# A change to a kernel

A Trainium2 kernel in raw Bass. Each change is traced through the code before it is run; then its result is given, and at the end why.

## The inputs

From the reference program:

~~~python
kernel_name = 'mk_flamingo_gated_d1_seqx_r2_81eb84'
~~~

The reference program's inputs, by name, type and shape:

~~~text
x: float32 [8, 512, 512]
ctx_1024: float32 [8, 512, 512]
g_xattn: float32 [1]
g_ffn: float32 [1]
L0_xattn_Wq_c: float32 [512, 512]
L0_xattn_bq_c: float32 [512]
L0_xattn_Wk_s: float32 [512, 512]
L0_xattn_bk_s: float32 [512]
L0_xattn_Wv_s: float32 [512, 512]
L0_xattn_bv_s: float32 [512]
L0_xattn_Wq_s: float32 [512, 512]
L0_xattn_bq_s: float32 [512]
L0_xattn_Wk_c: float32 [512, 512]
L0_xattn_bk_c: float32 [512]
L0_xattn_Wv_c: float32 [512, 512]
L0_xattn_bv_c: float32 [512]
L0_xattn_Wg: float32 [512, 1024]
L0_xattn_bg: float32 [512]
L0_ffn_router_w: float32 [512, 8]
L0_ffn_router_b: float32 [8]
L0_ffn_expert_w: float32 [8, 512, 512]
L0_ffn_expert_b: float32 [8, 512]
~~~

## The kernel

This version passes the check below. Parts that the changes do not touch are left out, as marked.

~~~python
from contextlib import ExitStack
import concourse.bass as bass
from concourse import mybir
from concourse.alu_op_type import AluOpType as ALU
F32 = mybir.dt.float32
F32R = mybir.dt.float32r
BF16 = mybir.dt.bfloat16
I32 = mybir.dt.int32
ACT = mybir.ActivationFunctionType
AX = mybir.AxisListType.X
P = 128
B, L, H, E = 8, 512, 512, 8
C = H // P
T = L // P
N = B * L
SCALE = float(H) ** -0.5
EPS = 1e-5
HI, LO = 0, 1
# ... lines 19 to 21 left out
EARLY = 20
ROWS, NORMED, PAIR, BIAS, BANK, OUT = 6, 3, 3, 7, 4, 4
LOADS = 4
# ... lines 25 to 30 left out
WG_S, A_X, A_C, CT, XT, WV_S, WV_C, WG_C, PAIRS = range(9)
# ... lines 32 to 39 left out
def gated_attention_and_experts(nc, x, ctx_in, g_xattn, g_ffn, Wq_c, bq_c, Wk_s, bk_s, bv_s,
# ... lines 41 to 45 left out
    x1_dram = nc.dram_tensor("x1_rows", (N + 1, ROWX), F32, kind="Internal").ap()
    x1_early = nc.dram_tensor("x1_rows_early", (N - L, ROWX), F32, kind="Internal").ap()
    list_dram = nc.dram_tensor("token_lists", (SLOTS, LINE), I32, kind="Internal").ap()
    with ExitStack() as top:
        def sb(name, shape, dt=F32):
            return top.enter_context(nc.sbuf_tensor(name, shape, dt))
        k = Shared()
        with ExitStack() as scope:
            k.slot_as_f32 = [scope.enter_context(nc.sbuf_tensor(f"slot{i}_as_f32", [P, 2, C, H], F32)) for i in range(9)]
# ... lines 55 to 58 left out
        k.u_row = sb("u_row", [P, 2, H])
        k.u_const = sb("u_const", [P, 2])
        k.c_col = sb("c_col", [P, 2, C])
# ... lines 62 to 70 left out
        k.minus_half = sb("minus_half", [P, 1])
# ... lines 72 to 79 left out
        k.mm_bank, k.tr_bank, k.u_bank = (
            [top.enter_context(nc.psum_tensor(f"{name}{i}", [P, 512], F32)) for i in range(n)]
            for name, n in (("mm", 2), ("tr", 2), ("u", C)))
        weights = weights_part(nc, top, k, x1_dram, list_dram,
# ... lines 84 to 91 left out
        with nc.Block(no_gpsimd_drain=True) as block:
# ... lines 93 to 105 left out
            def _(pe):
                attention.tensor(pe, weights.tensor(pe), experts.tensor(pe))
def product(pe, bank, lhsT, rhs, start=True, stop=True, before=lambda c: None):
    n = 0
    for c in range(C):
        before(c)
        for a, b in PASSES:
            last = pe.matmul(bank, lhsT(a, c), rhs(b, c), start=start and n == 0,
                             stop=stop and n == C * len(PASSES) - 1)
            n += 1
    return last
def await_count(engine, carrier, semaphore, count):
    engine.wait_ge(semaphore, count)
# ... lines 119 to 128 stand in the diff
    digits = [int(x) for x in name[len(kind):]]
    return kind, 0, digits[0] if len(digits) == 2 else 0, digits[-1]
# ... lines 131 to 137 stand in the diff
    def on_desk(n, rows=P):
        place[0] += n
        return desk[0:rows, HI].rearrange("p c h -> p (c h)")[:, place[0] - n:place[0]]
    folded = [[desk[:, LO, 2 * d + i] for i in range(2)] for d in range(2)]
    b_rows, b_cols, ones = on_desk(P, 7 * C), on_desk(4 * C), on_desk(P)
# ... lines 143 to 150 left out
    raw = [[k.slot_as_f32[WG_C][:, 0], k.slot_as_f32[WG_C][:, 1]],
           [k.slot_as_f32[CT][:, HI], k.slot_as_f32[CT][:, LO]]]
    pair = [[arena[:, WG_S], arena[:, PAIRS]], [arena[:, WG_S], arena[:, WV_C]]]
    raw_loaded, raw_loaded_2 = [sem(f"raw_loaded{c}") for c in range(C)], sem("raw_loaded_of_2")
    b_loaded, small_loaded, filled, drams_filled = sem("b_loaded"), sem("small_loaded"), sem("filled"), sem("drams_filled")
    consts, scalars_ready = sem("consts"), sem("scalars_ready")
# ... lines 157 to 163 stand in the diff
    VECTORS = ("bk_s", "bq_c", "bk_c", "bq_s", "bv_s", "bv_c", "bg")
    SMALL = 16 * 5
    def column(d, n, c):
        return b_cols[:, C * (2 * d + n) + c:C * (2 * d + n) + c + 1]
    def folded_so_far(d, n, c):
        return c + 1 if d == 0 else C + 2 * c + n + 1
    def sync(sp):
        def load_first(c):
            for i, name in enumerate(("Wq_c", "Wk_s")):
                sp.dma_start(raw[0][i][:, c], w[name][c * P:(c + 1) * P, :]).then_inc(raw_loaded[c], 16)
        def load_second():
            for i, name in enumerate(("Wq_s", "Wk_c")):
                sp.dma_start(raw[1][i], w[name].rearrange("(c p) h -> p c h", p=P)).then_inc(raw_loaded_2, 16)
# ... lines 177 to 186 left out
    def scalar(act):
# ... lines 188 to 192 left out
        def run(step):
            kind, _, d, i = step
            if kind == "B":
                act.wait_ge(b_tr, 1)
                act.activation(b_cols, b_bank[:, 0:4 * C], ACT.Copy)
                act.activation(k.bv_col[:].rearrange("p d c -> p (d c)"), b_bank[:, 4 * C:6 * C], ACT.Copy)
                act.activation(k.bg_half[:], b_bank[:, 6 * C:7 * C], ACT.Copy, scale=0.5).then_inc(b_ready, 1)
            elif kind == "W":
# ... lines 201 to 204 left out
                for n in range(2):
                    act.activation(pair[d][n][:, HI, i], raw[d][n][:, i], ACT.Copy).then_inc(nat_hi, 1)
                if d == 0 and i == 0:
                    load_vectors(FIRST_VECTORS, len(VECTORS))
# ... lines 209 to 214 stand in the diff
                    act.wait_ge(fold_read, 3)
                    act.wait_ge(router_split, 2 * PARTS - 1)
                act.wait_ge(group_mm, evicted[0])
                act.activation(arena[:, A_X + d, HI, i], bank[i][:], ACT.Copy).then_inc(group_hi, 1)
# ... lines 219 to 225 left out
    def gpsimd(pool):
        done = [0]
        def then(ins):
            done[0] += 1
            ins.then_inc(pool_chain, 1)
            pool.wait_ge(pool_chain, done[0])
# ... lines 232 to 237 left out
        pool.memset(k.minus_half[:], -0.5)
# ... lines 239 to 244 left out
        then(pool.iota(list_i, pattern=[[N, E]], base=0, channel_multiplier=0))
        pool.tensor_copy(k.rank_of_e[:], rank_i)
        pool.tensor_copy(k.tile_no[:], tile_i)
        pool.tensor_copy(k.list_start[:], list_i)
        pool.tensor_copy(k.list_end[:], list_i).then_inc(consts, 1)
# ... lines 250 to 256 stand in the diff
        return run, lists_filled
    def vector(dve):
        links = [0]
        def then(ins):
            links[0] += 1
            ins.then_inc(dve_links, 1)
            dve.wait_ge(dve_links, links[0])
# ... lines 264 to 273 left out
        def run(step):
            kind, _, d, i = step
            if kind == "BC":
                dve.wait_ge(b_ready, 1)
                by_direction = b_cols.rearrange("p (d i c) -> p d i c", d=2, i=2)
# ... lines 279 to 284 stand in the diff
            elif kind == "SC":
                for n in range(d + 1):
                    if i == 0:
                        ins = dve.tensor_scalar(folded[d][n], raw[d][n][:, i], column(d, n, i), None, ALU.mult)
                    else:
                        dve.wait_ge(folded_up, folded_so_far(d, n, i - 1))
                        ins = dve.scalar_tensor_tensor(folded[d][n], raw[d][n][:, i], column(d, n, i), folded[d][n],
                                                       ALU.mult, ALU.add)
                    ins.then_inc(folded_up, 1)
            elif kind == "W":
                for n in range(2):
# ... lines 296 to 312 stand in the diff
            elif kind in ("AE", "AL"):
                dve.wait_ge(group_hi, C * d + i + 1)
                dve.tensor_tensor(arena[:, A_X + d, LO, i], bank[i][:], f32(arena[:, A_X + d, HI, i]),
                                  ALU.subtract).then_inc(group_lo, 1)
        return run
    def tensor(pe):
        def first_matrix(i, ms):
            for n, (a, b) in enumerate(((HI, HI), (LO, HI), (HI, LO))):
# ... lines 321 to 324 left out
                for m in ms:
                    last = pe.matmul(bank[m][:], pair[0][0][:, a, i, m * P:(m + 1) * P], pair[0][1][:, b, i],
                                     start=i == 0 and n == 0, stop=i == C - 1 and n == len(PASSES) - 1)
                    if i == C - 1 and n == len(PASSES) - 1:
                        last.then_inc(group_mm, 1)
        def run(step):
# ... lines 331 to 335 left out
            elif kind == "AC":
                first_matrix(i, range(C) if i < C - 1 else range(C // 2))
            elif kind == "AD":
                first_matrix(i, range(C // 2, C))
            elif kind == "A":
# ... lines 341 to 355 stand in the diff
                    pe.wait_ge(fold_read, i)
                    if at == 1:
                        for m in range(C):
                            pe.matmul(column_bank[i][:, m:m + 1], folded[1][1][:, m * P:(m + 1) * P], ones[:, 0:1],
                                      start=True, stop=True)
                    if at == 0:
                        pe.matmul(column_bank[i][:, 2 * C:2 * C + E], ones, router_sum, start=True, stop=True)
                    pe.matmul(column_bank[i][:, C:C + 1], ones, b_const[:, at:at + 1], start=True, stop=True)
                    last = pe.matmul(row_bank[:], ones, folded[at][0], start=True, stop=True)
                last.then_inc(fold_mm, 1)
            elif kind == "WARM":
# ... lines 367 to 371 left out
    part.nat_lo, part.folded_up, part.fold_read, part.drams_filled = nat_lo, folded_up, fold_read, drams_filled
    part.group_mm, part.group_lo, part.router_split = group_mm, group_lo, router_split
    part.first_stats = first_stats
    return part
def steps_of_a_batch(first, last):
    def one(kind, rel, d, i):
        return [(kind, rel, d, i)]
    cur = lambda kind, d, i: one(kind, 0, d, i)
    prev = (lambda kind, i: one(kind, -1, 0, i)) if not first else (lambda kind, i: [])
    nxt = (lambda kind, i: one(kind, 1, 0, i)) if not last else (lambda kind, i: [])
# ... lines 382 to 389 stand in the diff
        s = prev("XR", 0) + prev("XR", 1) + cur("Q", 0, 0) + prev("XR", 2) + cur("Q", 0, 1) + prev("XR", 3)
        s += cur("Q", 0, 2) + prev("M", 0) + prev("M", 1) + prev("MX", 0) + prev("MX", 1) + prev("NT", 0) + prev("BS", 0)
        s += cur("Q", 0, 3) + prev("NT", 1) + prev("BS", 1) + prev("M", 2) + prev("M", 3)
        s += cur("S", 0, 0) + prev("NR", 0) + cur("S", 0, 1) + prev("MX", 2)
        s += cur("S", 0, 2) + prev("MX", 3) + prev("NR", 1) + cur("S", 0, 3) + prev("LG", 0) + cur("NP", 0, 3)
    opened = (lambda names: [step_of(name) for name in names.split()]) if first else (lambda names: [])
# ... lines 396 to 446 left out
def attention_part(nc, scope, top, k, x_rows, c_rows, x_columns, ctx_columns, x1_dram, x1_early, list_dram, expert_w,
                   late_weights, weights):
    arena, ident, ones_bf, before_bf = k.arena, k.ident, k.ones_bf, k.before_bf
    u_row, u_const, c_col, bv_col = k.u_row, k.u_const, k.c_col, k.bv_col
    bg_half, tanh_g, router_parts = k.bg_half, k.tanh_g, k.router_parts
    rank_of_e, list_end = k.rank_of_e, k.list_end
    minus_half, token_ids, in_tile = k.minus_half, k.token_ids, k.in_tile
# ... lines 454 to 456 left out
    def sem(name):
        return top.enter_context(nc.semaphore(name))
# ... lines 459 to 488 left out
    mm_bank, tr_bank, u_bank = k.mm_bank, k.tr_bank, k.u_bank
# ... lines 490 to 498 left out
    q_lo, v_lo, u_lo, pt_lo, ct_lo, xt_lo = (sem(n) for n in ("q_lo", "v_lo", "u_lo", "pt_lo", "ct_lo", "xt_lo"))
    neg_top_ready, exp_done, probs_ready = sem("neg_top_ready"), sem("exp_done"), sem("probs_ready")
    tanh_done, kept_ready, nd_ready, nd_used, mix_done = (
        sem(n) for n in ("tanh_done", "kept_ready", "nd_ready", "nd_used", "mix_done"))
    nt_first, nt_rest, nt_second, nt_third = (sem(n) for n in ("nt_first", "nt_rest", "nt_second", "nt_third"))
    x1_done, x1_stats, x1t_done = sem("x1_done"), sem("x1_stats"), sem("x1t_done")
    x_scaled, x1_scaled = sem("x_scaled"), sem("x1_scaled")
    x_stats, x_normed, x_dotted, c_dotted = sem("x_stats"), sem("x_normed"), sem("x_dotted"), sem("c_dotted")
    shifted, l_exp_done, one_hot_ready, ranks_read, slots_ready, gate_ready = (
        sem(n) for n in ("shifted", "l_exp_done", "one_hot_ready", "ranks_read", "slots_ready", "gate_ready"))
# ... lines 509 to 519 left out
    def per_dir(b, d, i):
        return 8 * b + 4 * d + i + 1
# ... lines 522 to 541 left out
        return in_tile[:, place_of("C", b, t), 0:H]
# ... lines 543 to 575 left out
    def load_expert(engine, n):
        place = EXPERT_ORDER[n]
        if place in (A_X, A_C, CT):
            engine.wait_ge(q_mm, per_dir(B - 1, 0 if place == A_X else 1, C - 1))
        elif place in (WV_S, WV_C, XT):
            engine.wait_ge(v_mm, per_dir(B - 1, 0 if place == WV_S else 1, T - 1))
        elif place == PAIRS:
            engine.wait_ge(u_mm, per_dir(B - 1, 1, C - 1))
# ... lines 584 to 589 left out
    def tr_bank_of(step):
        kind, rel, d, i = step
        if kind == "XT" and rel == 0 and i == T - 1:
            return mm_bank[1]
        if kind == "M" or kind == "XT" and rel == 0:
            return tr_bank[i % 2]
        return tr_bank[0 if kind in ("PT", "RK") else 1]
    IN_MM = ("Q", "V", "S", "G")
# ... lines 598 to 604 stand in the diff
                return tr_bank_of(("LG", rel, d, i))
            if kind == "MX":
                return tr_bank_of(("M", rel, d, i))
            if kind == "GS":
                return gate_bank[i]
            if kind in IN_TR:
# ... lines 611 to 616 stand in the diff
        kind, rel, d, i = step
        if kind == "Q":
            pe.wait_ge(q_lo, per_dir(b + rel, d, i))
        elif kind == "V":
            pe.wait_ge(v_lo, per_dir(b + rel, d, i))
        elif kind == "S":
            pe.wait_ge(exp_done, per_dir(b + rel, d, i))
        elif kind == "PT":
            pe.wait_ge(pt_lo, per_dir(b + rel, d, i))
        elif kind in ("G", "GS"):
            pe.wait_ge(tanh_done, per_batch(b + rel, i))
        elif kind == "XT":
            pe.wait_ge(xt_lo, per_batch(b + rel, i))
        elif kind == "M":
            pe.wait_ge(x1_done, per_batch(b + rel, i))
        elif kind == "LG":
            pe.wait_ge(lg_read, b + rel + 1)
        elif kind == "RK":
            pe.wait_ge(ranks_read, b + rel + 1)
    def sync(sp, weights_run, experts_run):
# ... lines 637 to 649 left out
        def load_residual(b):
            await_count(sp, waits_passed_sp, u_mm, per_dir(b, 1, C - 1))
            sp.dma_start(k.slot_as_f32[PAIRS][:, LO], x_columns[bass.ds(b, 1)].rearrange("o (c p) l -> p (o c) l", p=P)
                         ).then_inc(res_loaded[0], 16)
        def store_x1(b, t, last=False):
# ... lines 655 to 658 left out
        def store_stats(b, last=False):
# ... lines 660 to 669 left out
        def load_columns_of_c(b, first=False):
            if first:
                sp.wait_ge(weights.group_mm, C)
            else:
                await_count(sp, waits_passed_sp, q_mm, per_dir(b - 1, 1, C - 1))
            to = k.slot_as_f32[PAIRS if first else CT][:, LO]
            sp.dma_start(to, ctx_columns[bass.ds(b, 1)].rearrange("o (c p) l -> p (o c) l", p=P)).then_inc(ct_loaded, 16)
        def load_late(n):
            place, w = LATE[n], late_weights[n]
            if place == WG_C:
                sp.wait_ge(weights.nat_lo, 2 * C)
                sp.wait_ge(weights.fold_read, 1)
            elif place in (WV_C, WG_S):
                sp.wait_ge(weights.group_mm, 2 * C)
            sp.dma_start(k.slot_as_f32[place][:, LO], w.rearrange("(c p) o -> p c o", p=P)).then_inc(wt_loaded[n], 16)
        def load_next(b, first=False):
# ... lines 686 to 728 left out
        load_columns_of_c(0, first=True)
# ... lines 730 to 735 left out
        load_next(1, first=True)
# ... lines 737 to 766 left out
        for step in steps_after():
# ... lines 768 to 770 left out
            elif kind == "MX":
                store_x1(B - 1, i, last=True)
            elif kind == "RK":
                store_stats(B - 1, last=True)
    def tensor(pe, weights_run, experts_run):
        weights_group_lo, weights_router_split = weights.group_lo, weights.router_split
        held = {"mm0": None, "mm1": None, "tr0": None, "tr1": None}
        products = [0]
        def take(b, step, before_loop):
# ... lines 780 to 785 stand in the diff
                products[0] += 1
            if held[name]:
                ago, prev = held[name]
                wait_readers(pe, b - (before_loop - ago), prev)
            held[name] = before_loop, step
            return bank
        turn = [0]
        def transposes(bank, block_of):
            for n in range(4):
                last = pe.transpose(bank[:, tile(n)], block_of(n), ident[:])
            return last
        def run(b, steps):
            here = turn[0]
            for step in steps:
                kind, rel, d, i = step
                bb = b + rel
                if kind in IN_MM + IN_TR:
                    bank = take(b, step, here)
                elif kind in ("GC", "GS"):
                    bank = gate_bank[i]
# ... lines 806 to 813 stand in the diff
                            )).then_inc(q_mm, 1)
                elif kind == "V":
                    if here == 0 and i == 0:
# ... lines 817 to 819 left out
                elif kind == "S":
                    if d == 0 and i == 0:
                        pe.wait_ge(ct_lo, 4 * b + 4)
                    product(pe, bank[:], lambda a, c: q_pair[:, a, c, tile(i)],
                            lambda p, c: arena[:, keys_of(d), p, c],
                            before=lambda c: pe.wait_ge(q_lo, per_dir(b, d, c)) if i == 0 else None
                            ).then_inc(s_mm, 1)
                elif kind == "PT":
                    if i == 0:
                        if here == 0 and d == 0:
                            pe.wait_ge(weights.fold_read, 3)
                        pe.wait_ge(probs_ready, per_dir(b, d, 3))
                    transposes(bank, lambda n: probs[:, n, tile(i)]).then_inc(pt_tr, 1)
                elif kind == "U":
# ... lines 834 to 839 left out
                    pe.wait_ge(pt_lo, per_dir(b, d, i))
                    pe.wait_ge(v_lo, per_dir(b, d, i))
                    for m in range(C):
                        for n, (a, p) in enumerate(PASSES):
                            last = pe.matmul(u_bank[m][:], v_pair[:, i % 2, a, tile(m)], pt_pair[:, i % 2, p],
                                             start=i == 0 and n == 0, stop=i == T - 1 and n == 2)
                        if i == T - 1:
                            last.then_inc(u_mm, 1)
                elif kind == "G":
                    def attended_is_there(d):
                        return lambda c: pe.wait_ge(u_lo, per_dir(b, d, c)) if i == 0 else None
# ... lines 851 to 857 left out
                elif kind == "GC":
                    name = ("mm0", "mm1", "tr0", "tr1")[i]
                    ago, before = held[name]
                    wait_readers(pe, b - (here - ago), before)
                    held[name] = here, ("GS", rel, d, i)
                    last = product(pe, bank[:], lambda a, c: arena[:, WG_C, a, c, tile(i)],
                                   lambda p, c: c2s_pair[:, p, c], stop=False)
                    if i == T - 1:
                        last.then_inc(gc_mm, 1)
                elif kind == "GS":
                    product(pe, bank[:], lambda a, c: arena[:, WG_S, a, c, tile(i)],
                            lambda p, c: q_pair[:, p, c], start=False,
                            before=lambda c: pe.wait_ge(u_lo, per_dir(b, 1, c)) if i == 0 else None
                            ).then_inc(g_mm, 1)
                elif kind == "XT":
                    pe.wait_ge(x_normed, per_batch(bb, i))
# ... lines 874 to 878 left out
                elif kind == "LG":
                    bank = take(b, step, here) if i == 0 else tr_bank_of(step)
                    pe.wait_ge(nt_third, per_batch(bb, i))
                    if i == 0 and here < 2:
                        pe.wait_ge(weights_router_split, 2 * PARTS - 1)
                    for t in range(T):
                        for part in range(PARTS):
                            n, to = PARTS - part, PARTS * E * t
                            last = pe.matmul(bank[:, to:to + n * E], part_of_x1t(bb, i, part)[:, tile(t)],
                                             router_parts[:, i, 0:n].rearrange("p n e -> p (n e)"),
                                             start=i == t == part == 0,
# ... lines 890 to 895 stand in the diff
                elif kind == "RK":
                    pe.wait_ge(one_hot_ready, bb + 1)
                    for t in range(T):
# ... lines 899 to 902 left out
                    for s in range(T):
                        last = pe.matmul(bank[:, T * E:(T + 1) * E], ones_bf[:], one_hot[:, s],
                                         start=s == 0, stop=s == T - 1)
                    last.then_inc(rk_mm, 1)
# ... lines 907 to 912 left out
        for step in steps_after():
# ... lines 914 to 917 left out
    def scalar(act, weights_run, experts_run):
        banks = Banks()
        run_weights, fill_lists, lists_filled = weights_run
        def run(b, steps, first=False):
            for kind, rel, d, i in steps:
                bb = b + rel
                bank = banks.take((kind, rel, d, i))
                if kind == "Q":
                    act.wait_ge(q_mm, per_dir(b, d, i))
                    if first and d == 0 and i == 0:
                        act.wait_ge(weights.fold_read, 1)
                    act.activation(q_pair[:, HI, i], bank[:], ACT.Identity,
                                   bias=c_col[:, d, i:i + 1]).then_inc(q_hi, 1)
                elif kind == "V":
                    act.wait_ge(v_mm, per_dir(b, d, i))
                    act.activation(v_pair[:, i % 2, HI], bank[:], ACT.Copy).then_inc(v_hi, 1)
                elif kind == "S":
                    if d == 0 and i == 0 and not first:
                        act.wait_ge(x1t_done, 4 * b)
                    act.wait_ge(neg_top_ready, per_dir(b, d, i))
                    act.activation(probs[:, i], bank[:], ACT.Exp, bias=neg_top[:, d, i:i + 1], scale=SCALE,
                                   accum_out=p_sum[:, d, i:i + 1]).then_inc(exp_done, 1)
                elif kind == "PT":
                    act.wait_ge(pt_tr, per_dir(b, d, i))
                    act.activation(pt_pair[:, i % 2, HI], bank[:], ACT.Copy).then_inc(pt_hi, 1)
                elif kind == "U" and i == T - 1:
# ... lines 944 to 946 left out
                    for m in range(C):
                        act.wait_ge(u_mm, per_dir(b, d, m))
# ... lines 949 to 968 left out
                elif kind == "XT":
                    act.wait_ge(xt_tr, per_batch(bb, i))
                    act.activation(arena[:, XT, HI, :, tile(i)], bank[:].rearrange("p (c t) -> p c t", c=C),
                                   ACT.Copy).then_inc(xt_hi, 1)
                elif kind == "CT":
                    act.wait_ge(ct_loaded, 16 * (bb + 1))
                    if first and rel == 0 and i == 0:
                        act.wait_ge(weights.nat_lo, 4 * C)
                        act.wait_ge(weights.folded_up, 3 * C)
                    act.activation(arena[:, CT, HI, i], columns_of_c(bb, i), ACT.Copy).then_inc(ct_hi, 1)
                elif kind in ("WT", "WH"):
                    if C <= i < C + FILLS:
                        fill_lists(i - C)
                    if LATE[i // C] == WG_C and i % C == 0:
# ... lines 983 to 989 stand in the diff
                                   scale=stat[:, 2:3]).then_inc(x_normed, 1)
                elif kind == "MX":
                    act.wait_ge(m_tr, per_batch(bb, i))
# ... lines 993 to 999 left out
                    act.activation(x1_of(bb, i), bank[:], ACT.Copy).then_inc(x1_done, 1)
                elif kind == "NT":
# ... lines 1002 to 1004 left out
                    act.activation(part_of_x1t(bb, i, 0), x1t_of(bb, i), ACT.Copy).then_inc(nt_first, 1)
                elif kind == "NR":
                    act.wait_ge(nt_rest, per_batch(bb, i))
                    act.activation(part_of_x1t(bb, i, 1), rest_of(bb, i), ACT.Copy).then_inc(nt_second, 1)
# ... lines 1009 to 1013 left out
                elif kind == "EX":
                    e, c = expert_chunk(i)
                    act.wait_ge(ex_loaded[i // C + (1 if i >= E * C - C // 2 else 0)], 16)
                    act.activation(arena[:, e, HI, c], k.slot_as_f32[e][:, LO, c], ACT.Copy).then_inc(ex_hi, 1)
                elif kind in WEIGHTS_STEPS:
                    run_weights((kind, rel, d, i))
# ... lines 1020 to 1025 stand in the diff
        for step in steps_after():
            if step[0] in EXPERTS_STEPS:
                experts_run(step[0], step[3])
            else:
                run(B - 1, [step])
    def vector(dve, weights_run, experts_run):
        banks = Banks()
        chain = {"base": 0, "n": 0}
        def then(ins):
            chain["n"] += 1
            ins.then_inc(dve_chain, 1)
            dve.wait_ge(dve_chain, chain["base"] + chain["n"])
# ... lines 1038 to 1040 left out
        def normalise_rows(b, d, i):
            dve.wait_ge(exp_done, per_dir(b, d, i))
            then(dve.reciprocal(p_sum[:, d, i:i + 1], p_sum[:, d, i:i + 1]))
            dve.tensor_scalar(probs[:, i], probs[:, i], p_sum[:, d, i:i + 1], None,
                              ALU.mult).then_inc(probs_ready, 1)
        def low(to, bank, hi, bias=None):
# ... lines 1047 to 1049 left out
        def run(b, steps, here_first=False):
            for kind, rel, d, i in steps:
                bb = b + rel
                bank = banks.take((kind, rel, d, i))
                if kind == "Q":
                    dve.wait_ge(q_hi, per_dir(b, d, i))
                    low(q_pair[:, LO, i], bank[:], q_pair[:, HI, i], c_col[:, d, i:i + 1]).then_inc(q_lo, 1)
                elif kind == "V":
                    dve.wait_ge(v_hi, per_dir(b, d, i))
                    low(v_pair[:, i % 2, LO], bank[:], v_pair[:, i % 2, HI]).then_inc(v_lo, 1)
                elif kind == "S":
# ... lines 1061 to 1066 left out
                    dve.wait_ge(s_mm, per_dir(b, d, i))
# ... lines 1068 to 1076 left out
                elif kind == "PT":
                    dve.wait_ge(pt_hi, per_dir(b, d, i))
                    low(pt_pair[:, i % 2, LO], bank[:], pt_pair[:, i % 2, HI]).then_inc(pt_lo, 1)
                elif kind == "U" and i == T - 1:
                    to = c2s_pair if d == 0 else q_pair
                    for m in range(C):
                        dve.wait_ge(u_hi, per_dir(b, d, m))
                        low(to[:, LO, m], u_bank[m][:], to[:, HI, m], bv_col[:, d, m:m + 1]).then_inc(u_lo, 1)
                elif kind in ("G", "GS"):
# ... lines 1086 to 1088 left out
                    dve.scalar_tensor_tensor(mix, mix, 1.0, u_bank[i][:], ALU.subtract, ALU.mult).then_inc(nd_used, 1)
                    dve.wait_ge(nd_used, per_batch(b, i))
                    dve.scalar_tensor_tensor(mix, mix, -0.5, kept[i], ALU.mult, ALU.add).then_inc(mix_done, 1)
                elif kind == "ND":
                    dve.wait_ge(kept_ready, per_batch(b, i))
                    dve.scalar_tensor_tensor(u_bank[i][:], u_bank[i][:], bv_col[:, 1, i:i + 1], kept[i],
                                             ALU.add, ALU.subtract).then_inc(nd_ready, 1)
# ... lines 1096 to 1106 left out
                elif kind == "XS":
                    x_is_loaded(dve, bb, i)
                    if not (isinstance(bb, int) and bb == 0):
                        dve.wait_ge(x_normed, per_batch(bb, i) - 2)
                    bn_ready(dve.bn_stats(bn_x[:], x_of(bb, i)))
                    aggregated = dve.bn_aggr(x_stat_of(bb, i)[:, 0:2], bn_x[:])
                    if here_first and rel == 0:
                        then(aggregated)
                        var, rstd = (x_stat_of(bb, i)[:, n:n + 1] for n in (1, 2))
                        dve.tensor_scalar(rstd, var, EPS, None, ALU.add).then_inc(x_stats, 1)
# ... lines 1117 to 1124 stand in the diff
                elif kind == "XD":
                    dve.wait_ge(x_normed, per_batch(bb, i))
                    dve.tensor_tensor_reduce(out=junk[:], in0=x_of(bb, i), in1=u_row[:, 0], scale=SCALE,
                                             scalar=u_const[:, 0:1], op0=ALU.mult, op1=ALU.add,
                                             accum_out=row_next[:, 0, i:i + 1]).then_inc(x_dotted, 1)
                    dve.wait_ge(x_dotted, per_batch(bb, i))
                elif kind == "CD":
                    buf = place_of("C", bb, i)
                    dve.wait_ge(in_loaded[buf], loads_of("C", bb, i))
                    dve.tensor_tensor_reduce(out=junk[:], in0=c_of(bb, i), in1=u_row[:, 1], scale=SCALE,
                                             scalar=u_const[:, 1:2], op0=ALU.mult, op1=ALU.add,
                                             accum_out=(row_const if here_first and rel == 0 else row_next)[:, 1, i:i + 1]
                                             ).then_inc(c_dotted, 1)
                    dve.wait_ge(c_dotted, per_batch(bb, i))
                elif kind == "XR":
# ... lines 1140 to 1145 left out
                    dve.scalar_tensor_tensor(x1t_of(bb, i), probs[:, i], tanh_g[:, 0:1], residual_of(bb, i),
                                             ALU.mult, ALU.add).then_inc(x1t_done, 1)
# ... lines 1148 to 1169 left out
                elif kind == "EX":
                    e, c = expert_chunk(i)
                    dve.wait_ge(ex_hi, i + 1)
                    raw = k.slot_as_f32[e][:, LO, c]
                    dve.tensor_tensor(arena[:, e, LO, c], raw, f32(arena[:, e, HI, c]), ALU.subtract).then_inc(ex_lo, 1)
# ... lines 1175 to 1193 left out
                elif kind == "RK":
                    dve.wait_ge(rk_mm, bb + 1)
                    then(dve.tensor_tensor(l_pick[:], bank[:, 0:T * E].rearrange("p (t e) -> p t e", t=T),
                                           list_end[:].unsqueeze(1).to_broadcast([P, T, E]), ALU.add))
                    dve.tensor_tensor(list_end[:], list_end[:], bank[:, T * E:(T + 1) * E],
                                      ALU.add).then_inc(ranks_read, 1)
                    then(dve.tensor_tensor(l_pick[:], l_pick[:], one_hot[:], ALU.mult))
# ... lines 1201 to 1204 left out
                    then(dve.reduce_sum(l_max[:], l_exp[:], axis=AX))
                    then(dve.reciprocal(l_max[:], l_max[:]))
                    dve.tensor_scalar(stats[:, :, 3], l_max[:], tanh_g[:, 1:2], None,
# ... lines 1208 to 1213 stand in the diff
            chain["base"] = (b - 1) * DVE_LINKS + done
            run(b, steps_of_a_batch(False, False))
        assert chain["n"] == DVE_LINKS, chain["n"]
        chain.update(base=done + (B - 2) * DVE_LINKS, n=0)
        run(B - 1, steps_of_a_batch(False, True))
        for step in steps_after():
# ... lines 1220 to 1223 left out
    def gpsimd(pool, weights_run, experts_run):
        chain = {"base": 0, "n": 0}
        def then(ins):
            chain["n"] += 1
            ins.then_inc(pool_chain, 1)
            await_count(pool, waits_passed, pool_chain, chain["base"] + chain["n"])
        def deviation(stat):
            mean, var, rstd = stat[:, 0:1], stat[:, 1:2], stat[:, 2:3]
            then(pool.tensor_scalar(rstd, var, EPS, None, ALU.add))
            then(pool.tensor_tensor(rstd, rstd, minus_half[:], ALU.pow))
            return pool.tensor_scalar(var, mean, rstd, -1.0, ALU.mult, ALU.mult)
# ... lines 1235 to 1238 left out
        def run(b, steps, after=False):
            for kind, rel, d, i in steps:
                bb = b + rel
                if kind == "XS":
# ... lines 1243 to 1249 stand in the diff
                    await_count(pool, waits_passed, x1_stats, per_batch(bb, i))
                    deviation(stats[:, i]).then_inc(x1_scaled, 1)
                elif kind == "RK":
# ... lines 1253 to 1258 left out
                elif kind == "ID":
                    await_count(pool, waits_passed, listed, 16 * T * (bb + 1))
                    pool.tensor_scalar(token_ids[:], token_ids[:], float(L), None, ALU.add).then_inc(ids_ready, 1)
# ... lines 1262 to 1277 left out
        for step in steps_after():
# ... lines 1279 to 1291 left out
    part.mm_bank, part.u_bank = mm_bank, u_bank
# ... lines 1293 to 1295 left out
def experts_part(nc, top, k, x1_dram, x1_early, list_dram, out_rows, expert_b, attention):
    ident, list_start, list_end, tile_no = k.ident, k.list_start, k.list_end, k.tile_no
    weights = k.arena[:, 1:1 + E]
    def sem(name):
        return top.enter_context(nc.semaphore(name))
# ... lines 1301 to 1323 left out
    tr_bank, y_bank = attention.mm_bank, attention.u_bank
# ... lines 1325 to 1330 left out
        sem(n) for n in ("rows_normed", "rows_transposed", "rows_hi", "rows_lo", "expert_mm", "bias_added", "y_ready"))
    chain_s = sem("e_chain")
    def sync(sp):
# ... lines 1334 to 1337 left out
        def load_late_idx(group):
            first = EARLY + LOADS * group
# ... lines 1340 to 1424 left out
    def scalar(act):
# ... lines 1426 to 1436 left out
        def high(n):
            act.wait_ge(e_tr, n + 1)
            act.activation(n_pair[n % PAIR][:, HI], tr_bank[n % 2][:].rearrange("p (c t) -> p c t", c=C),
                           ACT.Copy).then_inc(e_hi, 1)
# ... lines 1441 to 1452 left out
    def vector(dve):
        links = [0]
        def then(ins):
            links[0] += 1
            ins.then_inc(chain_s, 1)
            dve.wait_ge(chain_s, links[0])
# ... lines 1459 to 1478 left out
        def starts_of(first, n):
# ... lines 1480 to 1485 left out
            dve.tensor_copy(start_i[:, first:first + n], t_of).then_inc(starts_ready, 1)
            then(dve.tensor_scalar(e_of, e_of, E - 1.0, None, ALU.min))
            dve.tensor_copy(expert_i[:, first:first + n], e_of).then_inc(experts_ready, 1)
# ... lines 1489 to 1518 left out
        def add_bias(n):
# ... lines 1520 to 1522 left out
            dve.scalar_tensor_tensor(rest, rest, rows[:, H + 3:H + 4], rows[:, 0:H],
                                     ALU.mult, ALU.add).then_inc(e_biased, 1)
        def finish(n):
# ... lines 1526 to 1529 left out
            dve.scalar_tensor_tensor(y[n % OUT], y_bank[n % BANK][:], row[n % ROWS][:, H + 3:H + 4], bias[n % BIAS],
                                     ALU.mult, ALU.add).then_inc(e_out, 1)
# ... lines 1532 to 1542 left out
    def tensor(pe):
        def transpose_rows(n):
# ... lines 1545 to 1549 left out
            for c in range(C):
                last = pe.transpose(tr_bank[n % 2][:, c * P:(c + 1) * P], normed[n % NORMED][:, c * P:(c + 1) * P],
                                    ident[:])
            last.then_inc(e_tr, 1)
# ... lines 1554 to 1592 left out
        args.append(nc.dram_tensor(name, a.shape, _mybir.dt.from_np(a.dtype), kind="ExternalInput").ap())
# ... lines 1594 to 1597 left out
~~~

## The check

Each version is built for the chip and then run in the instruction-level simulator with its race detector on. The run must end, and the outputs must be finite and agree with the reference within bounds. A version can fail by a data race, a semaphore race, a deadlock, NaN or inf, wrong values, a read of memory that it has not written, or a refusal by the build. The simulator fills memory that was never written with NaN and refuses most reads of bytes that still belong to an earlier tile. The race detector takes semaphore waits and drains, with what follows from them, as order. Queue order serves between TensorE's matmuls and transposes, except in the row-tile case below; on another engine it does not order a compute instruction's write after an earlier compute instruction's read, whatever the distance. It also counts as data races, when nothing orders them, two engines on one PSUM bank and 32-partition quadrant, reads included; two matmuls from different row tiles of one tiling mode into one bank and quadrant; and two Pool instructions in which different Q7 cores both read or both write the same 16 partitions, the cores being counted from each operand's start partition. A wait on an engine's compute instruction covers its earlier compute instructions. Most reads of SBUF or PSUM bytes last written under another tensor's name are refused, padding included.

## Change 1, to the kernel above

~~~diff
--- before.py
+++ after.py
@@ -119,10 +119,10 @@
     engine.sem_inc(carrier, 1)
 WARM = 20
 FIRST_VECTORS = 3
-WEIGHTS_STEPS = ("WARM", "B", "BC", "W", "SC", "AC", "AD", "A", "AE", "AH", "AL", "FOLD", "SM")
+WEIGHTS_STEPS = ("WARM", "B", "BC", "W", "ACC", "SC", "FR", "AC", "AD", "A", "AE", "AH", "AL", "FOLD", "SM")
 def opening_steps():
-    names = """WARM0 W00 AC00 W01 AC01 XS0 W02 XS1 XN0 XS2 W03 AC02 XN1 B0 XS3 XT0 XN2 AC03 XT1 XN3 AE00 AD03
-               XT2 XT3 FOLD0 AE01 AE02 AE03 W10 BC0"""
+    names = """WARM0 W00 AC00 W01 AC01 XS0 W02 XS1 XN0 XS2 W03 AC02 XN1 B0 XS3 XT0 XN2 AC03 XN3 XT1 AE00 AD03
+               XT2 XT3 AE01 AE02 AE03 ACC00 ACC01 W10 ACC02 ACC03 BC0"""
     return [step_of(name) for name in names.split()]
 def step_of(name):
     kind = name.rstrip("0123456789")
@@ -131,7 +131,7 @@
 def weights_part(nc, top, k, x1_dram, list_dram, w):
     arena, ident, desk = k.arena, k.ident, k.slot_as_f32[A_C]
     bank, b_bank, row_bank = k.u_bank, k.mm_bank[0], k.tr_bank[0]
-    column_bank = (k.mm_bank[0], k.tr_bank[1], k.tr_bank[1])
+    column_bank = (k.u_bank[3], k.tr_bank[1], k.tr_bank[1])
     def sem(name):
         return top.enter_context(nc.semaphore(name))
     place = [0]
@@ -157,7 +157,7 @@
     pool_chain, dve_links = sem("w_pool_chain"), sem("w_dve_chain")
     b_tr, b_ready = sem("b_transposed"), sem("b_ready")
     nat_hi, nat_lo = sem("nat_hi"), sem("nat_lo")
-    folded_up = sem("folded_up")
+    folded_up, folded_col = sem("folded_up"), sem("folded_col")
     router_split = sem("router_split")
     group_mm, group_hi, group_lo = sem("w_group_mm"), sem("w_group_hi"), sem("w_group_lo")
     fold_mm, fold_read = sem("fold_mm"), sem("fold_read")
@@ -209,6 +209,9 @@
             elif kind == "SM":
                 act.wait_ge(small_loaded, SMALL)
                 act.activation(k.tanh_g[:], g_raw, ACT.Tanh).then_inc(scalars_ready, 1)
+            elif kind == "FOLD" and i > 0:
+                act.wait_ge(fold_mm, i + 1)
+                act.activation(k.u_row[:, i - 1], row_bank[:], ACT.Copy).then_inc(fold_read, 1)
             elif kind in ("AE", "AH"):
                 evicted[0] += 1
                 if d == 1 and i == 0:
@@ -250,7 +253,8 @@
         pool.wait_ge(consts, 2)
         def run(step):
             kind, _, d, c = step
-            if kind == "FOLD" and c == 2:
+            if kind == "FOLD" and c == 1:
+                pool.wait_ge(group_mm, C)
                 pool.memset(fill_i, N).then_inc(filled, 1)
         def lists_filled():
             pool.wait_ge(drams_filled, 16 * FILLS)
@@ -279,6 +283,18 @@
                 product_of = b_product.rearrange("p (d c) -> p d c", d=2)
                 then(dve.tensor_tensor(product_of, by_direction[:, :, 0], by_direction[:, :, 1], ALU.mult))
                 then(dve.reduce_sum(b_const, product_of, axis=AX))
+            elif kind == "ACC":
+                if i == 0:
+                    dve.wait_ge(b_ready, 1)
+                    ins = dve.tensor_scalar(folded[0][1], raw[0][1][:, i], column(0, 1, i), None, ALU.mult)
+                else:
+                    dve.wait_ge(folded_col, i)
+                    ins = dve.scalar_tensor_tensor(folded[0][1], raw[0][1][:, i], column(0, 1, i), folded[0][1],
+                                                   ALU.mult, ALU.add)
+                ins.then_inc(folded_col, 1)
+            elif kind == "FR":
+                dve.wait_ge(fold_mm, 1)
+                dve.tensor_copy(k.c_col[:, 0], column_bank[0][:, 0:C]).then_inc(fold_read, 1)
             elif kind == "SM":
                 dve.wait_ge(scalars_ready, 1)
                 dve.reduce_sum(router_sum, router_sb.rearrange("p c e -> p e c"), axis=AX)
@@ -296,17 +312,14 @@
                     dve.wait_ge(nat_hi, 8 * d + 2 * i + n + 1)
                     dve.tensor_tensor(pair[d][n][:, LO, i], raw[d][n][:, i], f32(pair[d][n][:, HI, i]),
                                       ALU.subtract).then_inc(nat_lo, 1)
-            elif kind == "FOLD":
+            elif kind == "FOLD" and i > 0:
                 dve.wait_ge(fold_mm, i + 1)
-                if i != 1:
-                    ins = dve.tensor_copy(k.c_col[:, i // 2], column_bank[i][:, 0:C])
                 if i == 1:
                     sums = column_bank[i][:, 2 * C:2 * C + E].unsqueeze(1).to_broadcast([P, C, E])
                     then(dve.scalar_tensor_tensor(router_sb, sums, -1.0 / H, router_sb, ALU.mult, ALU.add))
-                if i != 0:
-                    dve.tensor_scalar(k.u_const[:, i - 1:i], column_bank[i][:, C:C + 1], SCALE, None, ALU.mult)
-                    ins = dve.tensor_copy(k.u_row[:, i - 1], row_bank[:])
-                ins.then_inc(fold_read, 1)
+                else:
+                    then(dve.tensor_copy(k.c_col[:, 1], column_bank[i][:, 0:C]))
+                then(dve.tensor_scalar(k.u_const[:, i - 1:i], column_bank[i][:, C:C + 1], SCALE, None, ALU.mult))
                 dve.wait_ge(fold_read, i + 1)
                 if i == 1:
                     split_router()
@@ -341,15 +354,17 @@
                 if i == 0:
                     pe.wait_ge(nat_lo, 16)
                     pe.wait_ge(group_lo, C)
+                if i == 3:
+                    pe.wait_ge(fold_read, 1)
                 product(pe, bank[i][:], lambda a, c: pair[1][0][:, a, c, i * P:(i + 1) * P],
                         lambda b, c: pair[1][1][:, b, c]).then_inc(group_mm, 1)
             elif kind == "FOLD":
                 if i == 0:
-                    pe.wait_ge(b_ready, 1)
+                    pe.wait_ge(folded_col, C)
+                    pe.wait_ge(group_lo, C)
                     for m in range(C):
-                        for c in range(C):
-                            last = pe.matmul(column_bank[0][:, m:m + 1], raw[0][1][:, c, m * P:(m + 1) * P],
-                                             column(0, 1, c), start=c == 0, stop=c == C - 1)
+                        last = pe.matmul(column_bank[0][:, m:m + 1], folded[0][1][:, m * P:(m + 1) * P], ones[:, 0:1],
+                                         start=True, stop=True)
                 else:
                     at = i - 1
                     pe.wait_ge(folded_up, folded_so_far(at, at, C - 1))
@@ -382,8 +397,8 @@
     late = (lambda *ns: [("WT", 0, 0, n) for n in ns]) if first else (lambda *ns: [])
     load = (lambda *ks: [("EX", 0, 0, n) for n in ks]) if last else (lambda *ks: [])
     if first:
-        names = """Q00 W11 SM0 Q01 W12 Q02 W13 SC00 SC01 Q03 SC02 SC03 A10 SC10 WT0 A11 SC11 SC12 FOLD1 SC13 XD0 CT0 A12
-                   CT1 WT1 CT2 A13 CT3 XD1 FOLD2 XD2 XD3 AH10 AH11 AL10 S00
+        names = """W11 FR0 SM0 W12 W13 Q00 Q01 FOLD0 Q02 Q03 SC00 SC01 SC02 SC03 A10 SC10 WT0 A11 SC11 SC12 FOLD1 SC13
+                   XD0 CT0 A12 CT1 WT1 CT2 A13 CT3 XD1 FOLD2 XD2 XD3 AH10 AH11 AL10 S00
                    AL11 WH2 S01 WL2 WH3 S02 WL3 S03 NP03"""
         s = [step_of(name) for name in names.split()]
     else:
@@ -598,7 +613,7 @@
     IN_TR = ("PT", "XT", "M", "RK")
     class Banks:
         def __init__(self):
-            self.n = 0
+            self.n, self.first = 0, True
         def take(self, step):
             kind, rel, d, i = step
             if kind == "LR":
@@ -611,6 +626,8 @@
                 return tr_bank_of(step)
             if kind not in IN_MM:
                 return None
+            if self.first and kind == "Q" and d == 0 and i > 1:
+                return tr_bank[i - 2]
             self.n += 1
             return mm_bank[(self.n - 1) % 2]
     def wait_readers(pe, b, step):
@@ -780,6 +797,8 @@
             if step[0] in IN_TR or step[0] == "LG":
                 bank = tr_bank_of(step)
                 name = "mm1" if bank is mm_bank[1] else "tr0" if bank is tr_bank[0] else "tr1"
+            elif before_loop == 0 and step[0] == "Q" and step[2] == 0 and step[3] > 1:
+                name, bank = f"tr{step[3] - 2}", tr_bank[step[3] - 2]
             else:
                 name = f"mm{products[0] % 2}"
                 bank = mm_bank[products[0] % 2]
@@ -806,8 +825,6 @@
                 if kind == "Q":
                     if i == 0 and d == 0:
                         pe.wait_ge(xt_lo, 4 * b + 4)
-                        if here == 0:
-                            pe.wait_ge(weights.fold_read, 1)
                     product(pe, bank[:], lambda a, c: arena[:, A_X + d, a, c, tile(i)],
                             lambda p, c: arena[:, queries_of(d), p, c], before=lambda c: (
                                 pe.wait_ge(weights_group_lo, C * d + c + 1) if i == 0 and here == 0 else None
@@ -890,6 +907,8 @@
                                              stop=i == C - 1 and t == T - 1 and part == PARTS - 1)
                     last.then_inc(lg_mm, 1)
                 elif kind in WEIGHTS_STEPS:
+                    if kind == "FOLD" and i == 1:
+                        pe.wait_ge(q_lo, per_dir(0, 0, 3))
                     weights_run(step)
                 elif kind in EXPERTS_STEPS:
                     experts_run(kind, i)
@@ -983,7 +1002,7 @@
                         act.wait_ge(weights.folded_up, C)
                     act.wait_ge(wt_loaded[i // C], 16)
                     act.activation(arena[:, LATE[i // C], HI, i % C], late_raw(i), ACT.Copy).then_inc(wt_hi, 1)
-                elif kind == "XN" and not (first and rel == 0):
+                elif kind == "XN" and not (first and rel == 0 and i == T - 1):
                     act.wait_ge(x_scaled, per_batch(bb, i))
                     rows, stat = x_of(bb, i), x_stat_of(bb, i)
                     act.activation(rows, rows, ACT.Identity, bias=stat[:, 1:2],
@@ -1020,6 +1039,7 @@
                 elif kind in EXPERTS_STEPS:
                     experts_run(kind, i)
         run(0, opening_steps() + steps_of_a_batch(True, False), first=True)
+        banks.first = False
         with act.Fori(1, B - 1) as b:
             run(b, steps_of_a_batch(False, False))
         run(B - 1, steps_of_a_batch(False, True))
@@ -1117,8 +1137,9 @@
                     else:
                         aggregated.then_inc(x_stats, 1)
                     dve.wait_ge(x_stats, per_batch(bb, i))
-                elif kind == "XN" and here_first and rel == 0:
+                elif kind == "XN" and here_first and rel == 0 and i == T - 1:
                     dve.wait_ge(x_scaled, per_batch(bb, i))
+                    dve.wait_ge(x_normed, T - 1)
                     rows, stat = x_of(bb, i), x_stat_of(bb, i)
                     dve.tensor_scalar(rows, rows, stat[:, 0:1], stat[:, 2:3], ALU.subtract,
                                       ALU.mult).then_inc(x_normed, 1)
@@ -1208,6 +1229,7 @@
                                       ALU.mult).then_inc(gate_ready, 1)
         then(dve.memset(stats_flat[:], 0.0))
         run(0, opening_steps() + steps_of_a_batch(True, False), here_first=True)
+        banks.first = False
         done = chain["n"]
         chain.update(n=0)
         with dve.Fori(1, B - 1) as b:
@@ -1243,7 +1265,11 @@
                     await_count(pool, waits_passed, x_stats, per_batch(bb, i))
                     stat = x_stat_of(bb, i)
                     if isinstance(bb, int) and bb == 0:
-                        pool.tensor_tensor(stat[:, 2:3], stat[:, 2:3], minus_half[:], ALU.pow).then_inc(x_scaled, 1)
+                        ins = pool.tensor_tensor(stat[:, 2:3], stat[:, 2:3], minus_half[:], ALU.pow)
+                        if i < T - 1:
+                            then(ins)
+                            ins = pool.tensor_scalar(stat[:, 1:2], stat[:, 0:1], stat[:, 2:3], -1.0, ALU.mult, ALU.mult)
+                        ins.then_inc(x_scaled, 1)
                     else:
                         deviation(stat).then_inc(x_scaled, 1)
                 elif kind == "BS":
~~~

### Trace

1. Inventory, in diff order.
 - Step names gain `ACC` and `FR`. The opening order puts XN3 before XT1, drops FOLD0 and adds ACC00..03.
 - `column_bank[0]` moves from mm_bank[0] to u_bank[3]. Semaphore `folded_col` is new.
 - ACT gains FOLD1/2: it copies row_bank to u_row and increments `fold_read`.
 - Pool's `fill_i` memset moves to FOLD1 with a wait on `group_mm` 4.
 - DVE gains ACC (writes folded[0][1]) and FR (writes c_col[:,0]). Its FOLD no longer increments `fold_read`.
 - PE: A13 waits `fold_read` 1, and FOLD0 uses folded[0][1] and ones.
 - The first-batch order changes. Q02/Q03 use tr_bank[0]/[1] through `Banks` and `take`. Q00 loses its `fold_read` wait, and FOLD1 waits `q_lo` 4.
 - XN0..2 of batch 0 move to ACT with a Pool bias. XN3 stays on DVE with a wait on `x_normed` 3.

2. Names. `"ACC02".rstrip(digits)` gives ACC, d=0, i=2. FR0 gives d=0, i=0. Engines compare kinds by equality, so `A` does not catch ACC. FOLD0 falls past the DVE and ACT branches because of `i > 0`.

3. ACC data. ACC00 waits `b_ready` 1, which ACT's B0 raises after writing b_cols. raw[0][1] was loaded before ACT's W0i copies, whose `nat_hi` DVE already awaited in W0i. ACC01..03 wait `folded_col` 1, 2, 3, so each link reads landed data. folded[0][1] is desk[:, LO, 1], which SC with d=0 never used (n in range(1)), and `on_desk` allots from HI. PE waits `folded_col` 4. Summing over c and then over partitions with ones gives the same number as the old four-matmul group.

4. Is ones written before FOLD0, which is now its first use? Its memset is left out. PE has passed `folded_col` from DVE and `xt_lo` 4, whose chain passes Pool's `x_scaled`. Set-up writes on either engine are covered.

5. u_bank[3]. FOLD0 waits `group_lo` 4. DVE's AE03 raises that after its own read, which itself waited on ACT's `group_hi`. FR0 reads after `fold_mm` 1. The next writer is A13, behind `if i == 3: pe.wait_ge(fold_read, 1)`. The start=True columns clear bits only, and nothing accumulates across them. No collision remains.

6. mm_bank[0]. ACT reads b_bank in B0, and Q00 writes that bank with `held["mm0"]` None and both the `b_ready` and `fold_read` waits gone. Is it open? Q00 waits `xt_lo` 4. The ACT XT evictions behind that count follow B0 on ACT, and a wait on an engine's compute instruction covers its earlier compute ones. That closes it.

7. Deadlock around FR0. DVE goes W11, FR0 (needs `fold_mm` 1), SM0, W12, W13, Q00. PE goes Q00, Q01, FOLD0; these need `xt_lo` 4, `group_lo` 4 and `folded_col` 4, all earlier on DVE. ACT's Q00 waits `fold_read` 1 from FR0. PE then runs Q02 and Q03, and FOLD1 waits `q_lo` 4, produced by DVE's Q03 before the SC steps. `folded_up` 4 follows from SC03. A10's `nat_lo` 16 comes from W13. No cycle.

8. Banks. PE's new branch is taken at before_loop 0, d=0, i=2 and 3, and skips `products[0] += 1`. `Banks.take` returns before `self.n += 1`. Both sides therefore drop two, and parity at the loop is unchanged. ACT and DVE set `first` False after batch 0. held tr0 was XT2 and tr1 was XT1, so `wait_readers` asks for `xt_lo`. FOLD1 overwrites both banks only after `q_lo` 4, which also covers ACT's reads.

9. `fold_read` is now incremented by two engines. FR0 makes 1. ACT's FOLD1 waits `fold_mm` 2, which PE raises after waiting `fold_read` 1. ACT's second increment follows PE's wait on 2. The values are ordered, so no semaphore race.

10. `fold_read` 2 no longer shows that DVE read tr_bank[1]. Can FOLD2's matmuls overwrite the FOLD1 sums? FOLD2 also waits `folded_up` = `folded_so_far(1,1,3)` = 4+6+1+1 = 12, which is SC13. SC13 stands after FOLD1 on DVE, and FOLD1's reads carry `then` waits. Closed.

11. After FOLD2, DVE reads c_col[:,1] and u_const from tr_bank[1]. PT writes tr_bank[0], which ACT has released through `fold_read` 3. A later tr_bank[1] writer such as GC or the next XT follows PE waits on DVE's `probs_ready`, `u_lo` or later results. ACT needs c_col[:,1] at Q10; before it, S00 waits `neg_top_ready`. That increment lies in left-out lines, though the softmax maximum precedes ACT's exponential and S00 stands after FOLD2. DVE's u_row readers follow its waits on `fold_read` 2 and 3.

12. Desk and slot reuse. AH10 writes A_C HI while DVE may still read b_cols? ACT waited `fold_mm` 3, hence SC13. router_sb is covered by the `router_split` wait. SP overwrites raw[0][1] after `fold_read` 1, which DVE raises after ACC03. The fill memset only gains a wait on a PE count already reached early.

13. XN arithmetic. Pool forms rstd, waits through `then`, and writes -mean*rstd into stat[:,1:2]. ACT computes x*rstd plus that. XN3 on DVE still uses the mean.

14. XS in batch 0 skips the `x_normed` wait. Does XS2 overwrite stat 0 while ACT's XN0 reads it? `per_batch - 2` implies two slots for later batches. `x_stat_of` is left out, but it takes bb, and `part.first_stats = first_stats` passes a separate statistics buffer for the first batch. With one slot per tile there is no reuse. This is the least certain point.

15. `x_normed`: ACT gives 1..3, and DVE waits 3 and then gives 4. ACT's 5 follows Pool's x_scaled, derived from a DVE XS issued after XN3. DVE's XN3 waits on ACT's XN2, before which ACT's XT0 needs only `x_normed` 1. No loop. Pool's batch-0 chain grows by three links; the later base is in left-out lines, with DVE's counterpart measured from `chain["n"]`.

16. Forecast: a pass. The riskiest access is FOLD2's write of tr_bank[1] after DVE lost its `fold_read` increment; `pe.wait_ge(folded_up, folded_so_far(at, at, C - 1))` closes it. The residual risk is the unseen first-batch statistics buffer, which would give a data race if it had two slots.

Verdict before the run: it passes the check (chance of passing: 77 in 100).

### Result

The version passed the check.

## Why change 1 passed

A near version failed with a semaphore race:

~~~text
SemaphoreRace: PE (I-5009) waits for semaphore $185 x_normed >= 3, which can be met by Activation (I-1488) (incremented it to 3) and also by DVE (I-2420) (incremented it to 4): on hardware the wait may pass after either.
~~~

From that version to this one:

~~~diff
--- before.py
+++ after.py
@@ -255,4 +255,5 @@
             kind, _, d, c = step
             if kind == "FOLD" and c == 1:
+                pool.wait_ge(group_mm, C)
                 pool.memset(fill_i, N).then_inc(filled, 1)
         def lists_filled():
@@ -1139,4 +1140,5 @@
                 elif kind == "XN" and here_first and rel == 0 and i == T - 1:
                     dve.wait_ge(x_scaled, per_batch(bb, i))
+                    dve.wait_ge(x_normed, T - 1)
                     rows, stat = x_of(bb, i), x_stat_of(bb, i)
                     dve.tensor_scalar(rows, rows, stat[:, 0:1], stat[:, 2:3], ALU.subtract,
~~~

The easiest place to break is `x_normed` in the opening batch, which now has two incrementing engines. ACT normalises XN0, XN1 and XN2 and raises it to 1, 2 and 3. DVE still does XN3 and raises it to 4. PE's XT steps wait on the count per tile, so XT2 needs 3, meaning that ACT's XN2 is done.

Without the added line, XN3's own wait is only on Pool's `x_scaled` 4, which does not show that ACT has done XN2. `dve.wait_ge(x_normed, T - 1)` makes DVE hold until the count is 3, so only ACT can supply the first three and only DVE the fourth.

The near version lacks that line. It also lacks Pool's `pool.wait_ge(group_mm, C)` before the `fill_i` memset, which does not bear on `x_normed`. Its message says that PE's wait for `x_normed >= 3` can be met by Activation's increment to 3 and also by DVE's to 4. XT2 could then transpose rows that ACT had not finished. The rule is the checker's: an increment that a wait did not count, and that could meet it in place of one it counted, must be ordered after that wait or after the increments that the wait counted.

The other new two-engine count, `fold_read`, is ordered. DVE's FR0 gives 1, and PE waits for 1 before the FOLD1 matmuls whose `fold_mm` releases ACT's increment to 2. The bank reuse holds too: FOLD2 waits `folded_up` 12, reached at SC13, after DVE's FOLD1 reads.

On a chip. No chip run of this version is shown, and a pass in the simulator leaves that open.

The trace in hindsight. The forecast was right. Step 15 decided it: ACT gives 1 to 3, DVE waits for 3 and then gives 4, the exact order whose absence failed the near version. The closing step nevertheless ranked FOLD2's bank reuse as riskiest.

Step 12 is false in "The fill memset only gains a wait": its trigger also moves, from `c == 2` to `c == 1`.

Step 4 (the memset of `ones`), step 11 (`neg_top_ready`), step 14 (`x_stat_of` and a separate statistics buffer) and step 15's later chain base rested on left-out lines or a guess. The pass leaves no checker fault in those places, including the doubt about two statistics slots.

To carry over. When some increments of a counted semaphore move to another engine, check that each later increment is ordered after the earlier increments or after the waits that count only those, or a consumer's wait can be met by the wrong producer.
